# A change to a kernel

A Trainium2 kernel in raw Bass. Each change is traced through the code before it is run; then its result is given, and at the end why.

## The inputs

The reference program's inputs, by name, type and shape:

~~~text
L0_attn_hidden_states: float32 [4, 1024, 128]
L0_attn_Wq: float32 [128, 128]
L0_attn_bq: float32 [128]
L0_attn_Wk: float32 [8, 128]
L0_attn_Wv: float32 [8, 128]
L0_attn_bv: float32 [8]
L0_attn_Wo: float32 [128, 128]
L0_attn_bo: float32 [128]
L0_ffn_w_gate: int32 [384, 128]
L0_ffn_w_up: int32 [384, 128]
L0_ffn_w_down: int32 [128, 384]
L1_attn_Wq: float32 [128, 128]
L1_attn_bq: float32 [128]
L1_attn_Wk: float32 [128, 128]
L1_attn_bk: float32 [128]
L1_attn_Wv: float32 [128, 128]
L1_attn_bv: float32 [128]
L1_attn_Wo: float32 [128, 128]
L1_attn_bo: float32 [128]
L1_attn_beta: float32 [1]
L1_ffn_w_gate: int32 [384, 128]
L1_ffn_w_up: int32 [384, 128]
L1_ffn_w_down: int32 [128, 384]
~~~

## The kernel

This version passes the check below. Parts that the changes do not touch are left out, as marked.

~~~python
import numpy as np
import concourse.bass as bass
from concourse import mybir
from contextlib import ExitStack
F32 = mybir.dt.float32
BF16 = mybir.dt.bfloat16
I32 = mybir.dt.int32
ACT = mybir.ActivationFunctionType
ALU = mybir.AluOpType
AX = mybir.AxisListType
ds = bass.ds
B, T, D = 4, 1024, 128
P = 128
H0, HD = 16, 8
HID = 384
BLK = HID // P
NT = B * T // P
TPC = 4
CH = TPC * P
# ... lines 20 to 23 left out
HG = 2
HPG = H0 // HG
PAIRS = B * HG
UNITS = 2 * PAIRS
KT = T // P
GROUPS = KT * 2
A_STEPS = TPC * HPG
PROWS = 6 * HD
# ... lines 32 to 34 left out
W_Q0, W_KV0, W_O0, W_Q1, W_K1, W_V1, W_O1 = range(7)
W_GATE, W_UP, W_DOWN = (7, 16), (10, 19), (13, 22)
NW = 25
def build(nc, x_in, wf_in, wi_in, vec_in, bo_in, out):
    ctx = ExitStack()
    with ctx:
        def sb(name, shape, dt=F32):
            return ctx.enter_context(nc.sbuf_tensor(name, shape, dt))
        def sem(name):
            return ctx.enter_context(nc.semaphore(name))
# ... lines 45 to 48 left out
        c_scr = nc.dram_tensor("c_scr", [PAIRS, 2, P, CH], F32, kind="Internal").ap()
        r_scr = nc.dram_tensor("r_scr", [PAIRS, 2, 4, 2, CH], F32, kind="Internal").ap()
# ... lines 51 to 56 left out
        xres = sb("xres", [P, NT, D])
        xnT = sb("xnT", [P, B * T])
        wT = sb("wT", [P, NW, D])
# ... lines 60 to 91 left out
        def carve(buffer, at):
            at = [at]
            def part(words):
                at[0] += words
                assert at[0] <= buffer.shape[-1], (at, buffer.shape)
                return buffer[:, at[0] - words:at[0]]
            return part
        part = carve(arena, 0)
# ... lines 100 to 102 left out
        int_words = part(18 * D)
        w_int = int_words.bitcast(I32).rearrange("p (n d) -> p n d", d=D)
        kvT, k_rest = part(T), part(T)
        k_parts = part(3 * T // 2).bitcast(BF16).rearrange("p (n t) -> p n t", n=3)
        q_rest = part(2 * CH).rearrange("p (s t) -> p s t", s=2)
        q_parts = part(3 * CH).bitcast(BF16).rearrange("p (s n t) -> p s n t", s=2, n=3)
        kvT0 = qf[0:32, 2:4, :].rearrange("p c t -> p (c t)")
        k_parts0 = qf[0:32, 4:7, :].rearrange("p c t -> p (c t)").bitcast(BF16).rearrange("p (n t) -> p n t", n=3)
        k_rest0 = ctx_raw[0:32, :, :].rearrange("p u t -> p (u t)")
        y_sb = part(2 * CH).rearrange("p (s t) -> p s t", s=2)
# ... lines 113 to 120 stand in the diff
        hid1, silu1, up1 = two(BLK), two(), two()
        (s_q, s_qn, s_k, s_kn, kv, kvn, c_kv, c_kvn, c_k, c_kn, p1, p2, p3, p4, attn) = (
            two() for _ in range(15))
        result = two().rearrange("p s (n d) -> p s n d", d=D)
        cn = qa[:].rearrange("p s h t -> p (s h t)").bitcast(F32)[:, 0:T]
        xn1 = qa[:].rearrange("p s h t -> p (s h t)").bitcast(F32)[:, T:2 * T].rearrange("p (n d) -> p n d", d=D)
        x1 = part(T).rearrange("p (n d) -> p n d", d=D)
        bt = 2 * TPC
        stats1, mv1 = stats[:, 0:bt, :], mv[:, 0:bt, :]
        def xnT1(b, n):
            at = b % 2 * T + n * CH
            return xnT[:, at:at + CH]
        ps = ctx.enter_context(nc.psum_tensor("ps", [P, 8, CH], F32))
# ... lines 134 to 155 left out
        k_stored = [sem(f"k_stored{n}") for n in range(HG)]
# ... lines 157 to 162 left out
        q_stored = [[sem(f"q_stored{n}_{g}") for g in range(HG)] for n in range(2)]
# ... lines 164 to 170 left out
        max_taken = sem("max_taken")
# ... lines 172 to 177 left out
        ctx_taken = sem("ctx_taken")
# ... lines 179 to 183 left out
        ctx_n_ready = sem("ctx_n_ready")
        ctx_n_stored = sem("ctx_n_stored")
# ... lines 186 to 188 left out
        y_done = [sem(f"y_done{n}") for n in range(2)]
        y_taken = sem("y_taken")
        x_added = [sem(f"x_added{n}") for n in range(2)]
# ... lines 192 to 196 left out
        x1_turned = sem("x1_turned")
        xnT1_ready = sem("xnT1_ready")
# ... lines 199 to 203 left out
        scans = sem("scans")
        ones_ready = sem("ones_ready")
        pair_ready = sem("pair_ready")
        den_step = sem("den_step")
        den_done = sem("den_done")
        num_step = sem("num_step")
        rden_ready = sem("rden_ready")
        attn_ready = sem("attn_ready")
        out_stored = [sem(f"out_stored{n}") for n in range(2)]
        block = ctx.enter_context(nc.Block())
        def wait(eng, s, count):
            if not isinstance(count, int) or count > 0:
                eng.wait_ge(s, count)
# ... lines 217 to 220 left out
        def pairs(body):
            for i in range(PAIRS):
                body(i)
        def batches(body):
            for b in range(B):
                body(b)
        def a_steps(n):
            def upto(m):
                return min(ALL_A, START_A + 2 * m - m // GROUPS)
            return range(upto(n), upto(n + 1))
        def head_and_tile(step):
# ... lines 232 to 243 stand in the diff
            return 4 + c % 3 if c >= EARLY else (7, 3)[c]
        def b_bank(g, k):
            return 4 + (4 * g + k) % 3
        def weigh(eng, op, tc, total, other, runs, s, n):
            for dst, q, run in ((total, s_q, runs[0]), (other, s_qn, runs[1])):
                op(dst[:, tc, :], q[:, tc, :], run[:, tc, :], ALU.mult).then_inc(s, 1)
            eng.wait_ge(s, n + 2)
            op(total[:, tc, :], total[:, tc, :], other[:, tc, :], ALU.add).then_inc(s, 1)
        def split_max(eng, ops, j):
            u, part = divmod(j, 2)
            par = u % 2
            src, parts = nm_turned[:, par, part, :], nm_parts[:, par, part, :, :]
            eng.wait_ge(negmax_turned, j + 1)
            wait(eng, m_in[par][part], 16 * M_LOADS * (u // 2))
            ops.tensor_copy(parts[:, 0, :], src).then_inc(nm_step, 1)
            eng.wait_ge(nm_step, MROWS * j + 1)
            ops.tensor_tensor(parts[:, 1, :], src, parts[:, 0, :], ALU.subtract).then_inc(nm_step, 1)
        def split_q(eng, c, step):
            s = c % 2
            parts = q_parts[:, s, :, :]
# ... lines 264 to 268 left out
            if step in (0, 2):
                dst, src = parts[:, step // 2, :], (qf[:, c, :], q_rest[:, s, :])[step // 2]
                copy = nc.scalar.copy if c >= SPLIT_FROM else nc.vector.tensor_copy
                copy(dst, src).then_inc(q_step, 1)
            else:
                dst, src, part = ((q_rest[:, s, :], qf[:, c, :], parts[:, 0, :]),
                                  (parts[:, 2, :], q_rest[:, s, :], parts[:, 1, :]))[step // 2]
                subtract = nc.gpsimd.tensor_tensor if c >= SPLIT_FROM else nc.vector.tensor_tensor
                subtract(dst, src, part, ALU.subtract).then_inc(q_step, 1)
        def split_k(eng, n, step):
            src, parts, rest = ((kvT0, k_parts0, k_rest0), (kvT, k_parts, k_rest))[n]
# ... lines 280 to 282 left out
            if step in (0, 2):
                copy = (nc.vector.tensor_copy, nc.scalar.copy)[n]
                copy(parts[:, 1 + step // 2, :], (src, rest)[step // 2][:, :]).then_inc(k_split[n], 1)
            else:
                dst, a, b = ((rest[:, :], src[:, :], parts[:, 1, :]),
# ... lines 288 to 291 left out
        def _(sp):
# ... lines 293 to 301 left out
            def store_q(c, g):
# ... lines 303 to 306 left out
                for scr, j, m in ((q_near, 0, 0), (q_near, 1, 1), (q_far, 0, 0), (q_far, 1, 2)):
                    dst = scr[:, j, u, :, :].rearrange("d h t -> h d t")
# ... lines 309 to 325 left out
            def load_b(i, par):
# ... lines 327 to 329 left out
                for dst, src in moves:
                    sp.dma_start(dst, src).then_inc(b_in[par], 16)
# ... lines 332 to 335 left out
            def load_m(i, par, part):
                j = 2 * (2 * i + par) + part
                sp.wait_ge(nm_step, MROWS * (j + 1))
                for p in range(MROWS):
                    for blk in range(MBLK):
                        dst = qb[PROWS + p:PROWS + p + 1, par, :, :].rearrange("p h (n b c) -> p (h n) b c", b=MBLK, c=32)
                        at = 32 * blk
                        sp.dma_start(dst[:, HALF_A * part:HALF_A * (part + 1), blk, :],
                                     nm_parts[at:at + HALF_A, par, part, p, :]).then_inc(m_in[par][part], 16)
            def store_ctx(i, par):
                dst = c_scr[ds(i, 1), par, :, :].squeeze(0)
                address(sp, dst)
                sp.wait_ge(ctx_taken, 2 * i + par + 1)
                sp.dma_start(dst, ctx_raw[:, par, :]).then_inc(ctx_stored[par], 16)
# ... lines 350 to 357 left out
            def store_rsum(p):
                dst = r_scr[ds(p, 1)].squeeze(0).rearrange("u g s (a t) -> (u g s a) t", t=64)
                address(sp, dst)
                sp.wait_ge(rsum_ready, p + 1)
                sp.dma_start(dst, rsum[:, :]).then_inc(rsum_stored, 16)
            def load_ctx(p):
                moves = []
                for par in range(2):
                    for s in range(2):
                        rows = slice(32 * s, 32 * s + 32)
                        moves.append((ctx_in[rows, par, :], c_rd[ds(p, 1), par, :, 8 * s:8 * s + 8, :].squeeze(0)))
                        moves.append((rec_in[rows, par, :], r_scr[ds(p, 1), par, :, s, :].squeeze(0).unsqueeze(1)
# ... lines 370 to 382 stand in the diff
            sp.wait_ge(k_split[0], 4)
            store_k(0, 0, k_stored[0])
            store_q(0, 0)
            sp.wait_ge(k_stored[0], 32)
# ... lines 387 to 413 left out
            sp.wait_ge(k_stored[0], 32 * HG)
# ... lines 415 to 419 left out
            sp.wait_ge(k_stored[1], 32 * (B - 1) * HG)
            for tc in range(2):
                for g in range(HG):
                    sp.wait_ge(q_stored[tc][g], 64 * B)
            def load_cn(b):
                src = n_scr[ds(2 * b, 2)].rearrange("i r t -> (i r) t")
                if b == 0:
                    sp.wait_ge(a_scores, A_STEPS * UNITS)
                sp.wait_ge(ctx_n_stored, 16 * min(2 * b + 2, PAIRS))
                wait(sp, proj_done, 2 * b)
                sp.dma_start(cn, src).then_inc(cn_loaded, 16)
            def during(i):
                last = isinstance(i, int) and i + 1 >= PAIRS
                last2 = isinstance(i, int) and i + 2 >= PAIRS
                if not is_first(i):
# ... lines 435 to 438 left out
                    load_sums(i - 1)
                load_m(i, 1, 0)
                if not is_first(i):
                    store_rsum(i - 1)
# ... lines 443 to 455 stand in the diff
                    load_m(i + 1, 0, 0)
                if not last2:
                    load_a(i + 2, 0)
            pairs(during)
# ... lines 460 to 481 stand in the diff
            tiles = xres[:, TPC * c:TPC * (c + 1), :]
            nc.gpsimd.tensor_tensor(tiles, tiles, y_sb[:, c % 2, :].rearrange("p (n d) -> p n d", d=D),
                                    ALU.add).then_inc(x_added[0], 1)
        @block.gpsimd
        def _(pool):
# ... lines 487 to 499 left out
            for e in range(2):
                nc.gpsimd.tensor_tensor(both[:, :, e], own[:, :, 0], own[:, :, 1], ALU.add).then_inc(pair_ready, 1)
            def hidden(layer, c, tc, act_g, up, hid, blocks=range(BLK)):
                wait(pool, y_done[layer], c - 1)
                for k in blocks:
                    n = BLK * c + k
                    slot = (BLK * tc + k) % 2
                    pool.wait_ge(gu_taken[layer], 2 * n + 2)
                    nc.gpsimd.tensor_tensor(hid[:, tc, k, :], act_g[:, slot, :], up[:, slot, :],
                                            ALU.mult).then_inc(h_ready[layer], 1)
# ... lines 510 to 515 left out
            for c in range(SPLIT_FROM, NC):
                hidden(0, c, c % 2, silu0, up0, hid0, range(2))
                split_q(pool, c, 1)
                hidden(0, c, c % 2, silu0, up0, hid0, range(2, BLK))
                split_q(pool, c, 3)
                add_y0(pool, c - 2)
            for c in range(NC - 2, NC):
# ... lines 523 to 530 stand in the diff
                tiles = xres[:, TPC * c:TPC * (c + 1), :]
                nc.gpsimd.tensor_tensor(tiles, tiles, bo_b[:, 0, :].unsqueeze(1).broadcast_to([P, TPC, D]),
                                        ALU.add).then_inc(x_biased, 1)
            for p in range(PAIRS):
                split_max(pool, nc.gpsimd, 4 * p + 2)
                bias_x(p)
                if p < PAIRS - 1:
                    split_max(pool, nc.gpsimd, 4 * p + 3)
                if p:
                    normalise(p - 1)
# ... lines 541 to 545 left out
            def den_product(b, tc):
                c = 2 * b + tc
                pool.wait_ge(scans, 3 * c + 1)
                wait(pool, den_done, c - 1)
                nc.gpsimd.tensor_tensor(p3[:, tc, :], s_q[:, tc, :], c_k[:, tc, :],
                                        ALU.mult).then_inc(den_step, 1)
            def numerator(b, tc):
                c = 2 * b + tc
                pool.wait_ge(scans, 3 * c + 3)
                wait(pool, attn_ready, c - 1)
                weigh(pool, nc.gpsimd.tensor_tensor, tc, p1, p2, (c_kv, c_kvn), num_step, 3 * c)
            def bias_x1(b):
                pool.wait_ge(proj_added, 2 * b + 2)
                for n in range(2):
                    nc.gpsimd.tensor_tensor(xres[:, ds(bt * b + TPC * n, TPC), :], x1[:, TPC * n:TPC * n + TPC, :],
# ... lines 561 to 581 stand in the diff
            act.dma_start(wT[:, 0:W_O0, :], wf_in[:, 0:W_O0, :]).then_inc(wf_loaded[0], 16)
            act.dma_start(cols[:, 0:8], vec_in).then_inc(vec_loaded, 16)
            act.dma_start(w_int[:, 0:9, :], wi_in[:, 0:9, :]).then_inc(wi_loaded[0], 16)
            act.dma_start(bo_b[:, :, :], bo_in.partition_broadcast(P)).then_inc(bo_loaded, 16)
            def silu_and_up(layer, n, at, act_g, up):
                slot = at % 2
                wait(act, h_ready[layer], n - 1)
                for r in range(2):
                    act.wait_ge(gu_done[layer], 2 * n + r + 1)
                    src = ps[:, gu_bank(layer, 2 * at + r), :]
                    if r == 0:
                        nc.scalar.activation(act_g[:, slot, :], src, ACT.Silu).then_inc(gu_taken[layer], 1)
                    else:
                        nc.scalar.copy(up[:, slot, :], src).then_inc(gu_taken[layer], 1)
            def take_xnT0(c):
                act.wait_ge(x_turned, c + 1)
                nc.scalar.copy(xnT[:, c * CH:(c + 1) * CH], ps[:, 2 + c % 2, :]).then_inc(xnT_ready, 1)
# ... lines 599 to 602 left out
            def take_kv(n):
                for h in range(2):
                    act.wait_ge(kv_proj[n], h + 1)
                    rows, dst = ((slice(0, 32), kvT0), (slice(0, P), kvT))[n]
# ... lines 607 to 612 left out
            def take_y0(c):
                act.wait_ge(y_done[0], c + 1)
                wait(act, x_added[0], c - 1)
                nc.scalar.copy(y_sb[:, c % 2, :], ps[:, 7, :]).then_inc(y_taken, 1)
# ... lines 617 to 625 left out
            act.dma_start(wT[:, W_O0:7, :], wf_in[:, W_O0:7, :]).then_inc(wf_loaded[1], 16)
# ... lines 627 to 641 left out
            act.wait_ge(k_stored[0], 32 * HG)
# ... lines 643 to 647 left out
            for c in range(SPLIT_FROM, NC):
                for k in range(BLK):
                    silu_and_up(0, BLK * c + k, (BLK * c + k) % (2 * BLK), silu0, up0)
# ... lines 651 to 655 left out
            def normalise1(b):
                act.wait_ge(ln_step, LN_STEPS * (b + 1))
                wait(act, x1_turned, 2 * b)
                for t in range(bt):
# ... lines 660 to 670 stand in the diff
                u = 2 * i + par
                act.wait_ge(pv_done, GROUPS * (u + 1))
                wait(act, ctx_stored[par], 16 * i)
                nc.scalar.copy(ctx_raw[:, par, :], ps[:, 7, :]).then_inc(ctx_taken, 1)
            def exps(i):
                for g in range(2 * GROUPS):
                    n = 2 * GROUPS * i + g
                    wait(act, pv_done, n - 1)
                    if is_first(i) and g == 1:
# ... lines 680 to 691 left out
            def heads(b, tc):
# ... lines 693 to 695 left out
                src = ps[:, QK_BANKS[2 * tc], :]
                nc.scalar.activation(s_q[:, tc, :], src, ACT.Sigmoid, bias=q_bias, scale=be).then_inc(sig_ready, 1)
                nc.scalar.activation(s_qn[:, tc, :], src, ACT.Sigmoid, bias=nq_bias, scale=nbe).then_inc(sig_ready, 1)
                act.wait_ge(qk1_done, 2 * c + 2)
                wait(act, scans, 3 * (c - 1))
                src = ps[:, QK_BANKS[2 * tc + 1], :]
                nc.scalar.activation(s_k[:, tc, :], src, ACT.Sigmoid, bias=k_bias, scale=be).then_inc(sig_ready, 1)
                nc.scalar.activation(s_kn[:, tc, :], src, ACT.Sigmoid, bias=nk_bias, scale=nbe).then_inc(sig_ready, 1)
# ... lines 704 to 716 stand in the diff
        @block.vector
        def _(dve):
            nc.vector.memset(table[:, :], 0.0)
            nc.vector.memset(negmax[:, :, :, :, :], 0.0).then_inc(negmax_zero, 1)
            def inverse_root(r, v, t, s, n):
                nc.vector.tensor_scalar(r.bitcast(I32), v.bitcast(I32), -0.5, ROOT_GUESS, ALU.mult, ALU.add
                                        ).then_inc(s, 1)
                for k in range(NEWTON):
                    at = n + 3 * k
                    dve.wait_ge(s, at + 1)
                    nc.vector.tensor_tensor(t, r, r, ALU.mult).then_inc(s, 1)
                    dve.wait_ge(s, at + 2)
                    nc.vector.scalar_tensor_tensor(out=t, in0=t, scalar=-0.5, in1=v, op0=ALU.mult,
                                                   op1=ALU.mult).then_inc(s, 1)
                    dve.wait_ge(s, at + 3)
                    nc.vector.scalar_tensor_tensor(out=r, in0=t, scalar=1.5, in1=r, op0=ALU.add,
                                                   op1=ALU.mult).then_inc(s, 1)
                dve.wait_ge(s, n + ROOT_STEPS)
            def statistics0(n):
                lo, hi = LN_GROUPS[n]
                m = hi - lo
                for t in range(lo, hi):
                    if t % TPC == 0:
                        dve.wait_ge(x_loaded[t // TPC], 16)
                    nc.vector.bn_stats(stats[:, t, :], xres[:, t, :]).then_inc(stats_step[n], 1)
# ... lines 742 to 745 left out
                nc.vector.tensor_scalar(vare[:, lo:hi], mv[:, lo:hi, 1], EPS, None, ALU.add).then_inc(stats_step[n], 1)
            def deviations0(n):
                lo, hi = LN_GROUPS[n]
                at = 2 * (hi - lo) + 1
                dve.wait_ge(stats_step[n], at)
                inverse_root(rstd[:, lo:hi], vare[:, lo:hi], tmp32[:, lo:hi], stats_step[n], at)
            def normalise0(c):
                for t in range(TPC * c, TPC * (c + 1)):
                    nc.vector.tensor_scalar(xn[:, t, :], xres[:, t, :], mv[:, t, 0:1], rstd[:, t:t + 1],
                                            ALU.subtract, ALU.mult).then_inc(xn_ready, 1)
            def cast_weights(n):
                dve.wait_ge(wi_loaded[n], 16)
                nc.vector.tensor_scalar(wT[:, 7 + 9 * n:16 + 9 * n, :], w_int[:, 9 * n:9 * n + 9, :], W_SCALE, None,
                                        ALU.mult).then_inc(w_cast, 1)
# ... lines 760 to 803 left out
            def turn_max(j):
                u, part = divmod(j, 2)
# ... lines 806 to 821 left out
            def invert_sums(p):
                dve.wait_ge(sums_in, 16 * (p + 1))
                wait(dve, rsum_stored, 16 * p)
                nc.vector.reciprocal(rsum[:, :], sums[:, :]).then_inc(rsum_ready, 1)
# ... lines 826 to 842 left out
            nc.vector.tensor_tensor(q_bias, dq_b, be, ALU.mult).then_inc(be_step, 1)
            nc.vector.tensor_tensor(k_bias, dk_b, be, ALU.mult).then_inc(be_step, 1)
            nc.vector.tensor_scalar(nbe, be, -1.0, None, ALU.mult).then_inc(be_step, 1)
            dve.wait_ge(be_step, 4)
            nc.vector.tensor_scalar(nq_bias, q_bias, -1.0, None, ALU.mult).then_inc(be_step, 1)
            nc.vector.tensor_scalar(nk_bias, k_bias, -1.0, None, ALU.mult).then_inc(be_step, 1)
            def add_proj(b, n):
                if n == 0:
                    wait(dve, xn1_ready, bt * b)
                    wait(dve, x1_biased, 2 * b)
                dve.wait_ge(x_biased, 2 * b + n + 1)
                dve.wait_ge(proj_done, 2 * b + n + 1)
                nc.vector.tensor_tensor(x1[:, TPC * n:TPC * n + TPC, :], xres[:, ds(bt * b + TPC * n, TPC), :],
                                        ps[:, 3, :].rearrange("p (n d) -> p n d", d=D),
                                        ALU.add).then_inc(proj_added, 1)
            def statistics(b):
                dve.wait_ge(proj_added, 2 * b + 2)
                for t in range(bt):
                    nc.vector.bn_stats(stats1[:, t, :], x1[:, t, :]).then_inc(bn_step, 1)
                dve.wait_ge(bn_step, bt * (b + 1))
                for t in range(bt):
                    nc.vector.bn_aggr(mv1[:, t, :], stats1[:, t, :]).then_inc(ln_step, 1)
                dve.wait_ge(ln_step, LN_STEPS * b + bt)
                nc.vector.tensor_scalar(vare[:, 0:bt], mv1[:, :, 1], EPS, None, ALU.add).then_inc(ln_step, 1)
            def normalise(b):
                dve.wait_ge(ln_step, LN_STEPS * b + bt + 1)
# ... lines 869 to 881 stand in the diff
                dve.wait_ge(sig_ready, 4 * c + 4)
                for dst, k in ((kv, s_k), (kvn, s_kn)):
# ... lines 884 to 894 stand in the diff
                wait(dve, num_step, 3 * (c - 1))
                wait(dve, den_step, c - 1)
                wait(dve, scans, 3 * c)
                for n, (dst, k) in enumerate(((c_k, s_k), (c_kv, kv), (c_kvn, kvn))):
# ... lines 899 to 910 stand in the diff
                nc.vector.tensor_tensor(attn[:, tc, :], p1[:, tc, :], p4[:, tc, :], ALU.mult).then_inc(attn_ready, 1)
# ... lines 912 to 950 stand in the diff
        def _(pe):
            def turn(dst, src):
                return nc.tensor.transpose(dst, src, ident[:, :])
            pe.wait_ge(ident_ready, 2)
            for n in range(WARM_UP):
                nc.tensor.matmul(ps[:, 7, 0:P], ident[:, :], ident[:, :], start=True, stop=True)
            def gate_or_up(layer, n, at, rhs):
                k, r = at // 2 % BLK, at % 2
                wait(pe, gu_taken[layer], n + 1 - GU_BANKS[layer])
                nc.tensor.matmul(ps[:, gu_bank(layer, at), :], wT[:, (W_GATE, W_UP)[r][layer] + k, :], rhs,
# ... lines 961 to 964 left out
            def down0(c, t):
# ... lines 966 to 968 left out
                for k in range(BLK):
                    last = nc.tensor.matmul(ps[:, 7, t * D:(t + 1) * D], hid0[:, c % 2, k, t * P:(t + 1) * P],
                                            wT[:, W_DOWN[0] + k, :], start=(k == 0), stop=(k == BLK - 1))
                if t == TPC - 1:
                    last.then_inc(y_done[0], 1)
            def project_kv(n):
                for h in range(2):
                    for b in range((1, B)[n]):
                        last = nc.tensor.matmul(ps[32 * b:32 * b + 32, h, :], wT[:, W_KV0, 0:32],
                                                xnT[:, b * T + h * CH:b * T + (h + 1) * CH], start=True, stop=True)
                    last.then_inc(kv_proj[n], 1)
# ... lines 980 to 982 left out
            def turn_v():
                pe.wait_ge(kvT_ready[1], 2)
                pe.wait_ge(gu_taken[0], 2 * BLK * SPLIT_FROM)
                for h in range(2):
                    for n in range(4):
                        k = 4 * h + n
                        last = turn(ps[:, 4 + h, n * P:(n + 1) * P], kvT[:, k * P:(k + 1) * P])
                    last.then_inc(v_turned, 1)
# ... lines 991 to 1008 left out
            def turn_xn0(c):
                pe.wait_ge((xn_ready, xn_late)[c // XN_LATE], TPC * (c % XN_LATE + 1))
                wait(pe, xnT_ready, c - 1)
                for n in range(TPC):
                    last = turn(ps[:, 2 + c % 2, n * P:(n + 1) * P], xn[:, TPC * c + n, :])
                last.then_inc(x_turned, 1)
# ... lines 1015 to 1037 left out
                down0(1, t)
            turn_v()
            project_q(EARLY)
            def project_ctx(b, n):
# ... lines 1042 to 1047 stand in the diff
                for t in range(TPC):
                    last = nc.tensor.matmul(ps[:, 3, t * D:(t + 1) * D],
                                            cn[:, n * CH + t * P:n * CH + (t + 1) * P], wT[:, W_O0, :],
                                            start=True, stop=True)
                last.then_inc(proj_done, 1)
            def turn_xn1(b, n):
# ... lines 1054 to 1063 stand in the diff
                par, s = divmod(pos, A_STEPS)
                h, tt = head_and_tile(s)
                rows = slice(UP, UP + PROWS)
                if half == 0:
                    if s == 0:
                        pe.wait_ge(a_in[par], A_LOADS * (loads + 1))
                    wait(pe, max_taken, a - 1)
# ... lines 1071 to 1099 left out
            def pv(i, g, half):
# ... lines 1101 to 1105 left out
                if u_g == 0:
                    wait(pe, ctx_taken, 2 * i + par)
                for q in range(4):
                    last = nc.tensor.matmul(ps[32 * q:32 * q + 32, 7, cols], v_st[:, par, kt, slot, :],
                                            probs[:, g % 2, q, cols], start=(u_g == 0 and half == 0),
                                            stop=(u_g == GROUPS - 1 and half == 1), skip_group_check=True)
                if half == 1:
                    last.then_inc(pv_done, 1)
# ... lines 1114 to 1122 left out
            def main(i):
                for g in range(2 * GROUPS):
# ... lines 1125 to 1139 left out
                        if len(steps) > 1:
                            a_half(steps[1], k)
                    if before:
                        pv(*before, 1)
# ... lines 1144 to 1151 stand in the diff
            pairs(main)
            for half in range(2):
                pv(PAIRS - 1, 2 * GROUPS - 1, half)
            def query(b, tc):
                if tc == 0:
                    pe.wait_ge(xnT1_ready, 2 * b + 2)
# ... lines 1158 to 1169 left out
            def value(b, tc):
                wait(pe, kv_ready, 2 * (2 * b + tc))
                nc.tensor.matmul(ps[:, 2, :], wT[:, W_V1, :], xnT1(b, tc), start=True, stop=True).then_inc(v1_done, 1)
            def pair_sums(b, tc):
                c = 2 * b + tc
                pe.wait_ge(den_step, c + 1)
                wait(pe, rden_ready, c)
                nc.tensor.matmul(ps[:, DEN_BANK, :], pair[:, :], p3[:, tc, :], start=True, stop=True
                                 ).then_inc(den_done, 1)
            def gates_and_ups(b, tc, blocks=range(2 * BLK)):
                for r in blocks:
                    at = 2 * BLK * tc + r
# ... lines 1182 to 1234 stand in the diff
HALF_A = A_STEPS // 2
START_A = A_STEPS + 12
ALL_A = UNITS * A_STEPS
EARLY = 2
SPLIT_FROM, SPLIT_AT = 3, 4
XN_LATE, WARM_UP = 6, 28
# ... lines 1241 to 1252 stand in the diff
    pairs = [np.ascontiguousarray(i[f"L0_attn_W{n}"]).T for n in "qkv"]
    kv0 = np.concatenate([pairs[1], pairs[2], np.zeros((D, D - 2 * HD), np.float32)], axis=1)
    weights = np.stack([pairs[0], kv0, i['L0_attn_Wo'].T, i['L1_attn_Wq'].T, i['L1_attn_Wk'].T, i['L1_attn_Wv'].T,
                        i['L1_attn_Wo'].T], axis=1)
    ints = []
    for n in range(2):
        ints += [i[f"L{n}_ffn_w_gate"].T, i[f"L{n}_ffn_w_up"].T,
                 i[f"L{n}_ffn_w_down"].T.reshape(BLK, P, D).transpose(1, 0, 2).reshape(P, BLK * D)]
    int_weights = np.concatenate(ints, axis=1).reshape(P, 6 * BLK, D)
# ... lines 1262 to 1287 left out
~~~

## The check

Each version is built for the chip and then run in the instruction-level simulator with its race detector on. The run must end, and the outputs must be finite and agree with the reference within bounds. A version can fail by a data race, a semaphore race, a deadlock, NaN or inf, wrong values, a read of memory that it has not written, or a refusal by the build. The simulator fills memory that was never written with NaN and refuses most reads of bytes that still belong to an earlier tile.

## Change 1, to the kernel above

~~~diff
--- before.py
+++ after.py
@@ -113,8 +113,8 @@
         hid0 = nat_words[:, 0:2 * BLK * CH].rearrange("p (s n t) -> p s n t", s=2, n=BLK)
         silu0 = int_words[:, 0:2 * CH].rearrange("p (s t) -> p s t", s=2)
         up0 = part(2 * CH).rearrange("p (s t) -> p s t", s=2)
-        spare = carve(xnT, T)
-        ctx_in, rec_in, ctx_n = (spare(T)[0:P // HG].rearrange("p (u t) -> p u t", u=2) for _ in range(3))
+        spare = carve(xnT, 2 * T)
+        ctx_in, rec_in = (spare(T)[0:P // HG].rearrange("p (u t) -> p u t", u=2) for _ in range(2))
         part = carve(arena, 0)
         def two(n=1):
             return part(2 * n * CH).rearrange("p (s n t) -> p s n t", s=2, n=n)[:, :, 0 if n == 1 else slice(0, n), :]
@@ -232,12 +232,20 @@
             part, s = divmod(step, HALF_A)
             tt, h = divmod(s, HPG // 2)
             return HPG // 2 * part + h, tt
+        def parts(b, tc):
+            if (b, tc) == (B - 1, 1):
+                return slice(0, TPC // 2), slice(TPC // 2, TPC)
+            return (slice(0, TPC),)
         def is_first(b):
             return isinstance(b, int) and b == 0
+        def y_bank(b, tc):
+            return ONES_BANK if (b, tc) == (B - 1, 1) else Y_BANK
         def is_last(b):
             return isinstance(b, int) and b == B - 1
         def is_last_pair(i):
             return isinstance(i, int) and i == PAIRS - 1
+        def turn_bank(b, n):
+            return 3 if n == 0 else DEN_BANK if b == 1 else 2
         def gu_bank(layer, at):
             return 4 + at % GU_BANKS[layer]
         def q_bank(c):
@@ -370,13 +378,14 @@
                                       .broadcast_to([4, HD, CH])))
                 address(sp, *(src for _, src in moves))
                 sp.wait_ge(rsum_stored, 16 * (p + 1))
+                wait(sp, ctx_n_stored, 16 * p)
                 for dst, src in moves:
                     sp.dma_start(dst, src).then_inc(ctx_loaded, 16)
             def store_ctx_n(p):
                 dst = n_scr[ds(p, 1)].squeeze(0)
                 address(sp, dst)
                 sp.wait_ge(ctx_n_ready, p + 1)
-                sp.dma_start(dst, ctx_n.rearrange("p u t -> p (u t)")).then_inc(ctx_n_stored, 16)
+                sp.dma_start(dst, ctx_in.rearrange("p u t -> p (u t)")).then_inc(ctx_n_stored, 16)
             sp.wait_ge(consts_ready, 2)
             for par in range(2):
                 sp.dma_start(kb[PROWS:PROWS + MROWS, par, :], ones_row[:, :]).then_inc(kb_ones, 16)
@@ -443,13 +452,13 @@
                     load_ctx(i - 1)
                 if not last:
                     load_a(i + 1, 1)
+                if last:
+                    load_cn(0)
                 store_ctx(i, 0)
                 if not last:
                     load_b(i + 1, 0)
                     load_v(i + 1, 0)
                 load_m(i, 1, 1)
-                if last:
-                    load_cn(0)
                 if not is_first(i):
                     store_ctx_n(i - 1)
                 if not last:
@@ -460,22 +469,22 @@
             def store(b, tc):
                 dst = out[ds(b, 1), tc * CH:(tc + 1) * CH, :].squeeze(0).rearrange("(n p) d -> p n d", p=P)
                 address(sp, dst)
-                sp.wait_ge(x_added[1], 2 * b + tc + 1)
-                sp.dma_start(dst, result[:, tc, :, :]).then_inc(out_stored[tc], 16)
+                for part in parts(b, tc):
+                    sp.wait_ge(x_added[1], 2 * b + tc + 1 + part.start // 2)
+                    sp.dma_start(dst[:, part, :], result[:, tc, part, :]).then_inc(out_stored[tc], 16)
             load_cn(1)
+            load_cn(2)
             store_ctx(PAIRS - 1, 1)
             load_sums(PAIRS - 1)
             store_rsum(PAIRS - 1)
             load_ctx(PAIRS - 1)
-            load_cn(2)
             store_ctx_n(PAIRS - 1)
+            load_cn(3)
             for b in range(B):
-                store(b, 0)
-                if b == 0:
-                    load_cn(3)
-                store(b, 1)
+                for tc in range(2):
+                    store(b, tc)
             for tc in range(2):
-                sp.wait_ge(out_stored[tc], 16 * B)
+                sp.wait_ge(out_stored[tc], 16 * (B + tc))
         def add_y0(pool, c):
             pool.wait_ge(y_taken, c + 1)
             pool.wait_ge((xn_ready, xn_late)[c // XN_LATE], TPC * (c % XN_LATE + 1))
@@ -523,8 +532,7 @@
                 add_y0(pool, c)
             def normalise(p):
                 pool.wait_ge(ctx_loaded, 128 * (p + 1))
-                wait(pool, ctx_n_stored, 16 * p)
-                nc.gpsimd.tensor_tensor(ctx_n, ctx_in, rec_in, ALU.mult).then_inc(ctx_n_ready, 1)
+                nc.gpsimd.tensor_tensor(ctx_in, ctx_in, rec_in, ALU.mult).then_inc(ctx_n_ready, 1)
             def bias_x(c):
                 pool.wait_ge(bo_loaded, 16)
                 pool.wait_ge(x_added[0], c + 1)
@@ -561,21 +569,21 @@
                                             bo_b[:, 1, :].unsqueeze(1).broadcast_to([P, TPC, D]),
                                             ALU.add).then_inc(x1_biased, 1)
             def mix(b):
-                if b == 0:
-                    bias_x1(0)
+                if is_first(b):
+                    for n in range(2):
+                        bias_x1(n)
                 den_product(b, 0)
                 numerator(b, 0)
+                hidden(1, 2 * b, 0, silu1, up1, hid1, range(2))
+                den_product(b, 1)
+                hidden(1, 2 * b, 0, silu1, up1, hid1, range(2, BLK))
+                hidden(1, 2 * b + 1, 1, silu1, up1, hid1, range(1))
+                numerator(b, 1)
+                hidden(1, 2 * b + 1, 1, silu1, up1, hid1, range(1, BLK))
                 if is_first(b):
                     normalise(PAIRS - 1)
-                hidden(1, 2 * b, 0, silu1, up1, hid1)
-                if is_last(b):
-                    numerator(b, 1)
-                else:
-                    den_product(b, 1)
-                    bias_x1(b + 1)
-                hidden(1, 2 * b + 1, 1, silu1, up1, hid1)
-                if not is_last(b):
-                    numerator(b, 1)
+                if b + 2 < B:
+                    bias_x1(b + 2)
             batches(mix)
         @block.scalar
         def _(act):
@@ -660,11 +668,9 @@
                     nc.scalar.activation(xn1[:, t, :], x1[:, t, :], ACT.Identity, bias=nmr[:, t:t + 1],
                                          scale=rstd[:, t:t + 1]).then_inc(xn1_ready, 1)
             def take_xnT1(b):
-                if b == 1:
-                    act.wait_ge(ctx_n_ready, PAIRS)
                 for n in range(2):
                     act.wait_ge(x1_turned, 2 * b + n + 1)
-                    nc.scalar.copy(xnT1(b, n), ps[:, 3 - n, :]).then_inc(xnT1_ready, 1)
+                    nc.scalar.copy(xnT1(b, n), ps[:, turn_bank(b, n), :]).then_inc(xnT1_ready, 1)
             def load_table(func):
                 nc.scalar.activation(table[:, :], table[:, :], func)
             def take_ctx(i, par):
@@ -704,13 +710,15 @@
             def mix(b):
                 for tc in range(2):
                     heads(b, tc)
+                if is_first(b):
+                    take_xnT1(1)
                 load_table(ACT.Silu)
+                if not is_first(b) and not is_last(b):
+                    normalise1(b + 1)
                 for at in range(2 * BLK):
-                    if at == BLK and not is_last(b):
-                        normalise1(b + 1)
-                    if at == 2 * BLK - 1 and not is_last(b):
+                    silu_and_up(1, 2 * BLK * b + at, at, silu1, up1)
+                    if at == BLK - 1 and not is_first(b) and not is_last(b):
                         take_xnT1(b + 1)
-                    silu_and_up(1, 2 * BLK * b + at, at, silu1, up1)
                 if not is_last(b):
                     load_table(ACT.Sigmoid)
             batches(mix)
@@ -869,13 +877,14 @@
                 inverse_root(rstd[:, 0:bt], vare[:, 0:bt], tmp32[:, 0:bt], ln_step, LN_STEPS * b + bt + 1)
                 nc.vector.scalar_tensor_tensor(out=nmr[:, 0:bt], in0=mv1[:, :, 0], scalar=-1.0, in1=rstd[:, 0:bt],
                                                op0=ALU.mult, op1=ALU.mult).then_inc(ln_step, 1)
-            def first_input():
+            def first_input(b):
                 for t in range(bt):
                     nc.vector.tensor_scalar(xn1[:, t, :], x1[:, t, :], mv1[:, t, 0:1], rstd[:, t:t + 1],
                                             ALU.subtract, ALU.mult).then_inc(xn1_ready, 1)
+            def first_copies():
                 for n in range(2):
                     dve.wait_ge(x1_turned, n + 1)
-                    nc.vector.tensor_copy(xnT1(0, n), ps[:, 3 - n, :]).then_inc(xnT1_ready, 1)
+                    nc.vector.tensor_copy(xnT1(0, n), ps[:, turn_bank(0, n), :]).then_inc(xnT1_ready, 1)
             def products(b, tc):
                 c = 2 * b + tc
                 dve.wait_ge(v1_done, c + 1)
@@ -884,11 +893,6 @@
                     nc.vector.scalar_tensor_tensor(out=dst[:, tc, :], in0=ps[:, 2, :], scalar=bv1c,
                                                    in1=k[:, tc, :], op0=ALU.add, op1=ALU.mult
                                                    ).then_inc(kv_ready, 1)
-            def last_den():
-                c = 2 * B - 1
-                dve.wait_ge(scans, 3 * c + 1)
-                dve.wait_ge(den_done, c)
-                nc.vector.tensor_tensor(p3[:, 1, :], s_q[:, 1, :], c_k[:, 1, :], ALU.mult).then_inc(den_step, 1)
             def running_sums(b, tc):
                 c = 2 * b + tc
                 dve.wait_ge(kv_ready, 2 * c + 2)
@@ -899,12 +903,12 @@
                     start = 0.0 if tc == 0 else dst[:, 0, CH - 1:CH]
                     nc.vector.tensor_tensor_scan(dst[:, tc, :], ps[:, ONES_BANK, :], k[:, tc, :], start,
                                                  ALU.mult, ALU.add).then_inc(scans, 1)
-                    if n == 0 and c == 2 * B - 1:
-                        last_den()
-            def divide(b, tc):
+            def invert(b, tc):
                 c = 2 * b + tc
                 dve.wait_ge(den_done, c + 1)
                 nc.vector.reciprocal(p4[:, tc, :], ps[:, DEN_BANK, :]).then_inc(rden_ready, 1)
+            def divide(b, tc):
+                c = 2 * b + tc
                 dve.wait_ge(num_step, 3 * c + 3)
                 wait(dve, y_done[1], c - 1)
                 dve.wait_ge(rden_ready, c + 1)
@@ -912,39 +916,49 @@
             def add_y1(tc, b):
                 wait(dve, out_stored[tc], 16 * b)
                 dve.wait_ge(x1_biased, 2 * b + 2)
-                dve.wait_ge(y_done[1], 2 * b + tc + 1)
-                nc.vector.tensor_tensor(result[:, tc, :, :], xres[:, ds(bt * b + TPC * tc, TPC), :],
-                                        ps[:, 7, :].rearrange("p (n d) -> p n d", d=D),
-                                        ALU.add).then_inc(x_added[1], 1)
+                for part in parts(b, tc):
+                    at = bt * b + TPC * tc
+                    dve.wait_ge(y_done[1], 2 * b + tc + 1 + part.start // 2)
+                    nc.vector.tensor_tensor(result[:, tc, part, :], xres[:, at + part.start:at + part.stop, :],
+                                            ps[:, y_bank(b, tc), :].rearrange("p (n d) -> p n d", d=D)[:, part, :],
+                                            ALU.add).then_inc(x_added[1], 1)
             for n in range(2):
                 add_proj(0, n)
             statistics(0)
             normalise(0)
-            first_input()
-            invert_sums(PAIRS - 1)
+            first_input(0)
+            first_copies()
+            for n in range(2):
+                add_proj(1, n)
+            statistics(1)
+            normalise(1)
+            dve.wait_ge(x1_turned, 2)
+            first_input(1)
             dve.wait_ge(exp_done, 4 * UNITS * GROUPS)
             nc.vector.memset(ps[:, ONES_BANK, :], 1.0).then_inc(ones_ready, 1)
             dve.wait_ge(ones_ready, 1)
             def mix(b):
                 if not is_first(b):
-                    divide(b - 1, 1)
-                if not is_last(b):
-                    add_proj(b + 1, 0)
+                    add_y1(0, b - 1)
                 products(b, 0)
                 running_sums(b, 0)
-                if not is_first(b):
-                    add_y1(0, b - 1)
+                if is_first(b):
+                    invert_sums(PAIRS - 1)
+                else:
+                    add_y1(1, b - 1)
                 products(b, 1)
-                if not is_last(b):
-                    add_proj(b + 1, 1)
-                    statistics(b + 1)
-                    normalise(b + 1)
                 running_sums(b, 1)
+                invert(b, 0)
                 divide(b, 0)
-                if not is_first(b):
-                    add_y1(1, b - 1)
+                if b + 2 < B:
+                    add_proj(b + 2, 0)
+                invert(b, 1)
+                divide(b, 1)
+                if b + 2 < B:
+                    add_proj(b + 2, 1)
+                    statistics(b + 2)
+                    normalise(b + 2)
             batches(mix)
-            divide(B - 1, 1)
             for tc in range(2):
                 add_y1(tc, B - 1)
         @block.tensor
@@ -1042,6 +1056,7 @@
                 pe.wait_ge(wf_loaded[1], 16)
                 if n == 0:
                     pe.wait_ge(cn_loaded, 16 * (b + 1))
+                    pe.wait_ge(max_taken, ALL_A)
                     wait(pe, xnT1_ready, 2 * b)
                 else:
                     pe.wait_ge(proj_added, 2 * b + 1)
@@ -1054,10 +1069,10 @@
                 pe.wait_ge(xn1_ready, bt * b + TPC * (n + 1))
                 if n == 0:
                     pe.wait_ge(proj_added, 2 * b + 2)
-                else:
+                elif b != 1:
                     wait(pe, kv_ready, 4 * b)
                 for t in range(TPC):
-                    last = turn(ps[:, 3 - n, t * P:(t + 1) * P], xn1[:, n * TPC + t, :])
+                    last = turn(ps[:, turn_bank(b, n), t * P:(t + 1) * P], xn1[:, n * TPC + t, :])
                 last.then_inc(x1_turned, 1)
             def a_half(a, half):
                 loads, pos = divmod(a, 2 * A_STEPS)
@@ -1144,8 +1159,10 @@
                     else:
                         for t in range(2, TPC):
                             down0(NC - 1, t)
-                    if is_last_pair(i) and g in (PROJECT_AT, PROJECT_AT + 2):
-                        project_ctx(0, (g - PROJECT_AT) // 2)
+                    for b in range(2):
+                        at = PROJECT_AT[b]
+                        if is_last_pair(i) and g in (at, at + 1):
+                            project_ctx(b, g - at)
                     if is_last_pair(i) and g == TURN_AT:
                         for n in range(2):
                             turn_xn1(0, n)
@@ -1182,53 +1199,60 @@
                     gate_or_up(1, 4 * BLK * b + at, at, xnT1(b, tc))
             def project(b, tc):
                 c = 2 * b + tc
+                bank = y_bank(b, tc)
                 pe.wait_ge(h_ready[1], BLK * (c + 1))
-                wait(pe, x_added[1], c)
-                for n in range(TPC):
-                    for k in range(BLK):
-                        nc.tensor.matmul(ps[:, 7, n * D:(n + 1) * D], hid1[:, tc, k, n * P:(n + 1) * P],
-                                         wT[:, W_DOWN[1] + k, :], start=(n == 0 and k == 0), stop=False,
-                                         skip_group_check=True)
-                pe.wait_ge(attn_ready, c + 1)
-                for n in range(TPC):
-                    last = nc.tensor.matmul(ps[:, 7, n * D:(n + 1) * D], attn[:, tc, n * P:(n + 1) * P], wT[:, W_O1, :],
-                                            start=False, stop=(n == TPC - 1), skip_group_check=True)
-                last.then_inc(y_done[1], 1)
+                if c == 0:
+                    pe.wait_ge(ctx_taken, UNITS)
+                if bank == ONES_BANK:
+                    pe.wait_ge(scans, 3 * (c + 1))
+                else:
+                    wait(pe, x_added[1], c)
+                for part in parts(b, tc):
+                    tiles = range(part.start, part.stop)
+                    for n in tiles:
+                        for k in range(BLK):
+                            nc.tensor.matmul(ps[:, bank, n * D:(n + 1) * D], hid1[:, tc, k, n * P:(n + 1) * P],
+                                             wT[:, W_DOWN[1] + k, :], start=(n == 0 and k == 0), stop=False,
+                                             skip_group_check=True)
+                    pe.wait_ge(attn_ready, c + 1)
+                    for n in tiles:
+                        last = nc.tensor.matmul(ps[:, bank, n * D:(n + 1) * D], attn[:, tc, n * P:(n + 1) * P],
+                                                wT[:, W_O1, :], start=False, stop=(n == TPC - 1), skip_group_check=True)
+                    last.then_inc(y_done[1], 1)
             pe.wait_ge(wdiff_ready, 6)
             pe.wait_ge(w_cast, 2)
             pe.wait_ge(pair_ready, 2)
             def mix(b):
                 query(b, 0)
                 value(b, 0)
-                if not is_last(b):
-                    project_ctx(b + 1, 0)
                 key(b, 0)
                 query(b, 1)
                 key(b, 1)
                 if is_first(b):
-                    pe.wait_ge(ctx_taken, UNITS)
+                    for n in range(2):
+                        turn_xn1(1, n)
                 else:
-                    project(b - 1, 0)
+                    project(b - 1, 1)
                 value(b, 1)
-                if not is_last(b):
-                    project_ctx(b + 1, 1)
                 pe.wait_ge(sig_ready, 8 * b + 6)
-                gates_and_ups(b, 0)
+                gates_and_ups(b, 0, range(2))
+                if is_first(b):
+                    pe.wait_ge(xnT1_ready, 4)
                 pair_sums(b, 0)
-                if not is_first(b):
-                    project(b - 1, 1)
-                gates_and_ups(b, 1, range(TPC))
-                if is_last(b):
-                    pair_sums(b, 1)
-                else:
+                gates_and_ups(b, 0, range(2, 2 * BLK))
+                if not is_first(b) and not is_last(b):
                     for n in range(2):
                         turn_xn1(b + 1, n)
+                gates_and_ups(b, 1, range(TPC))
+                if b + 2 < B:
+                    project_ctx(b + 2, 0)
+                pair_sums(b, 1)
                 gates_and_ups(b, 1, range(TPC, 2 * BLK))
-                if not is_last(b):
-                    pair_sums(b, 1)
+                if b + 2 < B:
+                    project_ctx(b + 2, 1)
+                project(b, 0)
             batches(mix)
-            for tc in range(2):
-                project(B - 1, tc)
+            project(B - 1, 1)
 A_LOADS, B_LOADS = 16 * 4, 16 * 4
 MBLK = P // 32
 M_LOADS = MROWS * MBLK
@@ -1241,12 +1265,12 @@
 STORED_FIRST = 6
 PIECES = NC - EARLY - 1 + (2 * BLK + TPC) * (NC - SPLIT_FROM)
 LN_GROUPS = ((0, 2 * TPC), (2 * TPC, NT))
-PROJECT_AT, TURN_AT = 24, 30
+PROJECT_AT, TURN_AT = (19, 27), 25
 ROOT_GUESS, NEWTON = 1597463007.0, 3
 ROOT_STEPS = 1 + 3 * NEWTON
 LN_STEPS = 2 * TPC + 1 + ROOT_STEPS + 1
 GU_BANKS = (3, 2)
-DEN_BANK, ONES_BANK = 1, 6
+DEN_BANK, ONES_BANK, Y_BANK = 1, 6, 7
 QK_BANKS = (0, 4, 5, 0)
 _INS = ['L0_attn_hidden_states', 'weights', 'int_weights', 'vectors', 'output_biases']
 def _layout(np, i):
~~~

### Trace

1. Hunks in order.
- `spare` starts at 2T of `xnT`; `ctx_n` is dropped.
- `parts`, `y_bank` and `turn_bank` are added.
- `load_ctx` gains a wait on `ctx_n_stored`, and `store_ctx_n` stores `ctx_in`.
- `load_cn` calls move on the SP queue.
- `store`, `add_y1` and `project` split batch 3, tc 1 into two parts in bank 6.
- Pool `normalise` works in place, and Pool `mix` is reordered.
- ACT `take_xnT1` and `normalise1` move; DVE `first_input` also serves batch 1.
- `last_den` goes, and `invert` leaves `divide`.
- PE `project_ctx`, `turn_xn1`, `project` and `mix` are reordered; `PROJECT_AT` becomes (19, 27) and `TURN_AT` 25.

2. `xnT` layout. `ctx_in` holds words 2T..3T and `rec_in` 3T..4T, while `xnT1(b, n)` uses 0..2T. The removed wait `act.wait_ge(ctx_n_ready, PAIRS)` guarded an overlap that no longer exists. Is the in-place product safe? `load_ctx(p)` waits for `ctx_n_stored` 16p, so the store of p-1, and its multiply before it, are over. `store_ctx_n(p-1)` is issued in `during(p)` and `load_ctx(p)` in `during(p+1)`, so SP does not block itself.

3. `load_cn(0)` before `store_ctx(7, 0)`. It waits for `a_scores` 512. Here `START_A` is 44, so `upto` in the last pair is 478+2g, less 1 from g=16; 512 is reached in g=17. `load_m(7, 1, 1)` behind it needs the last max, which needs the same scores, so no new cycle comes from that wait. `ctx_n_stored` 32 is old by then. `load_cn(2)` needs 96 (stores 0 to 5) and `proj_done` 4.

4. Last pair on PE. `project_ctx(0, *)` runs at g=19 and 20, after `max_taken` 512, so the A banks are drained. `turn_xn1(0)` at g=25 writes banks 3 and 2. `project_ctx(1, 0)` at g=27 waits for `xnT1_ready` 2, which `first_copies` gives; `project_ctx(1, 1)` waits for `proj_added` 3. On DVE `add_proj(1, 0)` needs `xn1_ready` 8 and `x1_biased` 2. Pool's `bias_x1(0)` needs only `proj_added` 2. The chain closes.

5. DVE batch 1. `statistics(1)` and `normalise(1)` reuse `mv1` and `rstd`: may `first_input(0)` still be reading them? `add_proj(1, 0)` waited for `xn1_ready` 8, so those reads ended. `first_input(1)` overwrites `xn1` after `x1_turned` 2. `LN_STEPS` is 8+1+10+1=20, and both batches count 20. ACT then does `normalise1(2)` after `ln_step` 60, which follows DVE's increments of `xn1_ready` to 16 through `add_proj(2, 0)`; the two incrementing engines are ordered.

6. Bank 1 serves both `turn_xn1(1, 1)` and `pair_sums`. The PE waits for `xnT1_ready` 4 before `pair_sums(0, 0)`, and ACT's `take_xnT1(1)` comes right after `heads(0, 1)`, before the Silu loop. Bank 3 for `turn_xn1(1, 0)` has `proj_added` 4. Batch 2 uses bank 2 after `kv_ready` 8, and `query(2, 0)` waits for `xnT1_ready` 6 before the next value. ACT copies after at=2, exactly the six gates and ups issued ahead of the turn.

7. Tail loads. SP has `load_cn(2)`, `store_ctx(7, 1)`, `load_sums(7)`, `store_rsum(7)`, `load_ctx(7)`, `store_ctx_n(7)`, `load_cn(3)`. DVE runs `invert_sums(7)` in `mix(0)` and Pool runs `normalise(7)` at the end of its `mix(0)`. `load_cn(3)` needs `proj_done` 6, from `project_ctx(2, 1)`, which needs only `cn_loaded` 48 and DVE's `proj_added` 5. No cycle.

8. Layer 1 counts. `den_product(0, 1)` needs `scans` 4; `running_sums(0, 1)` waits for zero earlier `num_step`. `pair_sums(0, 1)` needs `rden_ready` 1, from `invert(0, 0)`. `divide(1, 0)` needs `y_done[1]` 1, from `project(0, 0)` at the end of PE `mix(0)`; `divide(1, 1)` needs 2, from `project(0, 1)` in `mix(1)`. `project(0, 1)` needs `x_added[1]` 1, from `add_y1(0, 0)` at the start of DVE `mix(1)`. `bias_x1(2)` and `bias_x1(3)` end Pool's `mix(0)` and `mix(1)`, so `x1_biased` reaches 6 and 8 in time. `project(0, 0)` itself takes over the wait `ctx_taken` 16 for bank 7.

9. Final split. `parts(3, 1)` is (0..2, 2..4) and the bank is 6. `project(3, 1)` waits for `scans` 24, so the scans' reads of the ones are over. Accumulation: `start=(n == 0 and k == 0)` clears the whole bank's bits once; tiles 2 and 3 then overwrite on their first matmul and add after. That is sound. `y_done[1]` goes 7, 8, 9; `add_y1` waits for 8 and 9; `x_added[1]` is 8 and 9; `store` waits for 8 and 9; `out_stored[1]` ends at 80 = 16*(4+1). The counts agree.

10. Who holds bank 6 between `y_done` 8 and 9? After part 0, PE executes `last.then_inc(y_done[1], 1)` and the loop goes straight to part 1: six matmuls from `hid1` into columns 256 to 511 of bank 6, then `pe.wait_ge(attn_ready, c + 1)`, already satisfied in part 0, then two more. Nothing there waits for `x_added[1]`. DVE meanwhile passes `dve.wait_ge(y_done[1], 2 * b + tc + 1 + part.start // 2)` at 8 and reads `ps[:, y_bank(b, tc), :]` columns 0 to 255, on all 128 partitions.

11. Does another wait separate them? DVE first does `add_y1(0, 3)`, which reads bank 7 after `y_done` 7; that can delay the read but does not order it behind part 1. Part 1's matmuls need nothing from DVE beyond `attn_ready` 8, given before. The bytes are disjoint, but the Trainium skill's PSUM page says a TensorE write and a VectorE read of one bank and quadrant at once raise a collision even at disjoint columns, and that the guard must be by bank and quadrant. The other bank reuses traced above wait for the reader: `project_ctx` n=1 on `proj_added`, `project` in bank 7 on `x_added[1]`. This one does not.

12. Remaining places. `add_y1(0, 3)` reads bank 7 while PE writes bank 6, which is safe; that is the gain of `y_bank`. Pool operands stay in SBUF. Some bank choices of `a_half`, and the opening waits of `heads`, are in left-out lines, so no finding rests on them.

13. Weighing. Values, counts and waits close, and no deadlock shows. The one fault is the unordered pair in bank 6: part 1's matmul writes against DVE's part 0 read, in the same bank and all quadrants, close in time in the tail. It is a PSUM bank conflict if the detector works by bank; only a byte-granular detector would let it through. The forecast is a data race.

Verdict before the run: it fails with a data race (chance of passing: 36 in 100).

### Result

The version failed with a data race.

~~~text
PsumBankConflict: PSUM bank conflict (core 0): DVE READ(ps) and the earlier PE WRITE(ps) both use PSUM bank 6, partitions 0-31, and nothing orders them: the earlier instruction is PE instruction #4598 and engine DVE is only synchronized with PE instructions through #4590.
Prior Instruction I-12858 :  PE Matmult out=[dt.float32@ps_set+3456:[[4096, 128], [1, 128]]] in=[dt.float32@wT_set+768:[[3200, 128], [1, 128]], dt.float32@arena_set+20352:[[22528, 128], [1, 128]]] start_tensor_calc=False stop_tensor_calc=True tile_size=(128, 128) tile_position=(0, 0)  update:S[y_done1]++1
Current Instruction I-5860 : DVE TensorTensor wait:S[y_done1]>=8 out=[dt.float32@arena_set+20992:[[22528, 128], [1, 256]]] in=[dt.float32@xres_set+3584:[[4096, 128], [1, 256]], dt.float32@ps_set+3072:[[4096, 128], [1, 256]]] op=AluOpType.add  update:S[x_added1]++1
~~~

## Trying a fix

Steps 10 and 11 found this fault. PE #4598, `y_done1` 9, ends part 1 of `project(3, 1)` in bank 6; DVE, synchronized through #4590 by `y_done1` 8, reads part 0 there. A repair must separate the parts: bank 7, behind `x_added[1]` 7, keeps their overlap.

~~~diff
--- before.py
+++ after.py
@@ -239,6 +239,6 @@
         def is_first(b):
             return isinstance(b, int) and b == 0
-        def y_bank(b, tc):
-            return ONES_BANK if (b, tc) == (B - 1, 1) else Y_BANK
+        def y_bank(b, tc, start):
+            return ONES_BANK if (b, tc, start) == (B - 1, 1, 0) else Y_BANK
         def is_last(b):
             return isinstance(b, int) and b == B - 1
@@ -921,5 +921,6 @@
                     dve.wait_ge(y_done[1], 2 * b + tc + 1 + part.start // 2)
                     nc.vector.tensor_tensor(result[:, tc, part, :], xres[:, at + part.start:at + part.stop, :],
-                                            ps[:, y_bank(b, tc), :].rearrange("p (n d) -> p n d", d=D)[:, part, :],
+                                            ps[:, y_bank(b, tc, part.start), :].rearrange(
+                                                "p (n d) -> p n d", d=D)[:, part, :],
                                             ALU.add).then_inc(x_added[1], 1)
             for n in range(2):
@@ -1200,23 +1201,23 @@
             def project(b, tc):
                 c = 2 * b + tc
-                bank = y_bank(b, tc)
                 pe.wait_ge(h_ready[1], BLK * (c + 1))
                 if c == 0:
                     pe.wait_ge(ctx_taken, UNITS)
-                if bank == ONES_BANK:
-                    pe.wait_ge(scans, 3 * (c + 1))
-                else:
-                    wait(pe, x_added[1], c)
                 for part in parts(b, tc):
+                    bank = y_bank(b, tc, part.start)
+                    if bank == ONES_BANK:
+                        pe.wait_ge(scans, 3 * (c + 1))
+                    else:
+                        wait(pe, x_added[1], c)
                     tiles = range(part.start, part.stop)
                     for n in tiles:
                         for k in range(BLK):
                             nc.tensor.matmul(ps[:, bank, n * D:(n + 1) * D], hid1[:, tc, k, n * P:(n + 1) * P],
-                                             wT[:, W_DOWN[1] + k, :], start=(n == 0 and k == 0), stop=False,
+                                             wT[:, W_DOWN[1] + k, :], start=(n == part.start and k == 0), stop=False,
                                              skip_group_check=True)
                     pe.wait_ge(attn_ready, c + 1)
                     for n in tiles:
                         last = nc.tensor.matmul(ps[:, bank, n * D:(n + 1) * D], attn[:, tc, n * P:(n + 1) * P],
-                                                wT[:, W_O1, :], start=False, stop=(n == TPC - 1), skip_group_check=True)
+                                                wT[:, W_O1, :], start=False, stop=(n == part.stop - 1), skip_group_check=True)
                     last.then_inc(y_done[1], 1)
             pe.wait_ge(wdiff_ready, 6)
~~~

Part 0 stays in bank 6 and part 1 goes to bank 7, after `add_y1(0, 3)` has read it and raised `x_added[1]` to 7. That read needs only `y_done[1]` 7, so no cycle arises. Part 1 now needs its own start flag, which the patch supplies; all semaphore totals stay. The remaining risk is a fault in the tail, such as the split stores, that the stop at bank 6 hid. Chance of passing: 90 in 100.

The patched version passed the check.

The pass confirms the cause and that the split stores add no fault. The patch cures the fault: part 1 has its own bank, and DVE's read of part 0 can still overlap part 1's matmuls. It gives up part 1's freedom from `add_y1(0, 3)`, whose read of bank 7 it now awaits. That read needs more than `y_done[1]` 7: `add_y1(0, 3)` also waits for `out_stored[0]` 48 and `x1_biased` 8, and it stands behind `divide(3, 1)` on DVE. None of these needs part 1, so there is still no cycle. The new `stop` flag was not tested alone, and the patched version was not run on a chip. No other printed place needs the mend.

## Why change 1 failed

The rule that decides is by bank and quadrant: the Trainium skill's PSUM page says that a TensorE write and a VectorE read there at once collide even at disjoint columns. Before the change `wait(pe, x_added[1], c)` stood before the writes of each `project`, and one `y_done[1]` count followed the whole bank. By that page an overlap on a chip would raise `PSUM_COLLISION` and give wrong reads; not run.

The trace in hindsight. The forecast before the run was right. Steps 10 and 11 decided it, and they hold.

Step 7 is false in "needs only `cn_loaded` 48 and DVE's `proj_added` 5": `project_ctx` also waits for `wf_loaded[1]` 16 and, at n=0, for `max_taken` 512 and `xnT1_ready` 4. The absence of a cycle still stands.

The result settles step 13's doubt about a "byte-granular detector": the check works by bank. Step 12 leaves the left-out bank choices of `a_half` open; the patched version's pass shows no conflict there.

To carry over. When one PSUM bank's result is split into parts, each signalled to a reader on another engine, check that the later part's matmuls wait for that read, or go to another bank or to other quadrants of it; disjoint columns of the bank do not separate them.
